# A change to a kernel

A Trainium2 kernel in raw Bass. Each change is traced through the code before it is run; then its result is given, and at the end why.

## The inputs

From the reference program:

~~~python
kernel_name = 'mk_flamingo_gated_d4_seqx_r8_118cc3'
~~~

The reference program's inputs, by name, type and shape:

~~~text
x: float32 [32, 64, 128]
ctx_768: float32 [32, 64, 96]
g_xattn: float32 [4]
g_ffn: float32 [4]
L0_xattn_W_d2v: float32 [128, 96]
L0_xattn_b_d2v: float32 [128]
L0_xattn_W_img: float32 [128, 128]
L0_xattn_b_img: float32 [128]
L0_xattn_W_txt: float32 [128, 128]
L0_xattn_b_txt: float32 [128]
L0_xattn_W_att0: float32 [64, 128]
L0_xattn_b_att0: float32 [64]
L0_xattn_W_att1: float32 [64, 128]
L0_xattn_b_att1: float32 [64]
L0_xattn_W_f1: float32 [512, 256]
L0_xattn_b_f1: float32 [512]
L0_xattn_W_f2: float32 [128, 512]
L0_xattn_b_f2: float32 [128]
L0_ffn_w_gate: float32 [384, 128]
L0_ffn_w_up: float32 [384, 128]
L0_ffn_w_down: float32 [128, 384]
L1_xattn_W_Q: float32 [128, 128]
L1_xattn_W_K: float32 [96, 128]
L1_xattn_W_V: float32 [96, 128]
L1_xattn_W_O: float32 [128, 128]
L1_xattn_ln_lat_g: float32 [128]
L1_xattn_ln_lat_b: float32 [128]
L1_xattn_ln_in_g: float32 [96]
L1_xattn_ln_in_b: float32 [96]
L1_ffn_switch_w: float32 [128, 8]
L1_ffn_switch_b: float32 [8]
L1_ffn_w1: float32 [8, 128, 512]
L1_ffn_b1: float32 [8, 512]
L1_ffn_w2: float32 [8, 512, 128]
L1_ffn_b2: float32 [8, 128]
L2_xattn_Wq: float32 [128, 128]
L2_xattn_bq: float32 [128]
L2_xattn_Wk: float32 [96, 128]
L2_xattn_bk: float32 [128]
L2_xattn_Wv: float32 [96, 128]
L2_xattn_bv: float32 [128]
L2_xattn_Wo: float32 [128, 128]
L2_xattn_bo: float32 [128]
L2_ffn_ln1_g: float32 [128]
L2_ffn_ln1_b: float32 [128]
L2_ffn_attn_w: float32 [128, 128]
L2_ffn_ln2_g: float32 [128]
L2_ffn_ln2_b: float32 [128]
L2_ffn_gate_w: float32 [8, 128]
L2_ffn_gate_proj: float32 [8, 512, 128]
L2_ffn_up_proj: float32 [8, 512, 128]
L2_ffn_down_proj: float32 [8, 128, 512]
L3_xattn_Wq: float32 [128, 1024]
L3_xattn_Wk: float32 [96, 1024]
L3_xattn_Wv: float32 [96, 1024]
L3_xattn_Wo: float32 [1024, 128]
L3_xattn_bo: float32 [128]
L3_ffn_gate_w: float32 [128, 8]
L3_ffn_gate_b: float32 [8]
L3_ffn_w1: float32 [8, 128, 512]
L3_ffn_b1: float32 [8, 512]
L3_ffn_w2: float32 [8, 512, 128]
L3_ffn_b2: float32 [8, 128]
~~~

## The kernel

This version passes the check below. Parts that the changes do not touch are left out, as marked.

~~~python
from contextlib import ExitStack
import numpy as np
import concourse.bass as bass
from concourse import mybir
F32 = mybir.dt.float32
BF16 = mybir.dt.bfloat16
I32 = mybir.dt.int32
U32 = mybir.dt.uint32
ALU = mybir.AluOpType
ACT = mybir.ActivationFunctionType
AX = mybir.AxisListType
RED = bass.bass_isa.ReduceOp
P = 128
B, S, D, C = 32, 64, 128, 96
T = B * S
NT = T // P
NG = B // 4
GT = 4 * S
CH = 512
NC = T // CH
E = 8
F = 512
NF = F // P
I0 = 384
NI = I0 // P
BLK = 32
EPS = 1e-5
TABLE = 14080
ARENA = TABLE + 3 * E * F
MAGIC = 1.5 * 2.0 ** 23
TOPK = {1: 1, 2: 2, 3: 2}
NQ = {l: -(-(TOPK[l] * NT + E - 1) // 4) * 4 for l in TOPK}
QB = {l: sum(NQ[m] for m in TOPK if m < l) for l in TOPK}
HMM = {1: 1, 2: 2, 3: 1}
HB = {l: sum(NQ[m] * HMM[m] for m in TOPK if m < l) for l in TOPK}
KB = {l: sum(TOPK[m] for m in TOPK if m < l) for l in TOPK}
GB = {l: NG * (l - 1) for l in TOPK}
UB = {l: 4 * GB[l] for l in TOPK}
WE = {1: 2 * F + D + NF, 2: 3 * F, 3: 2 * F + D + NF}
UNITS = 4
LAYERS = 4
class Own:
    def __init__(self, eng, sem, default):
        self.eng, self.sem, self.default = eng, sem, default
        self.base, self.n, self.pending = {}, {}, []
    def __call__(self, ins, name=None, by=1):
        name = name or self.default
        ins.then_inc(self.sem(name), by)
        self.add(name, by)
        return ins
    def add(self, name, by):
        self.n[name] = self.n.get(name, 0) + by
        if name not in self.pending:
            self.pending.append(name)
    def wait(self):
        for name in self.pending:
            self.eng.wait_ge(self.sem(name), self.base.get(name, 0) + self.n[name])
        self.pending = []
    def enter(self, i, steps):
        self.outer, self.steps = dict(self.n), steps
        for name, k in steps.items():
            self.base[name] = self.n.get(name, 0) + i * k
            self.n[name] = 0
    def leave(self, turns):
        for name, k in self.steps.items():
            assert self.n[name] == k, (name, self.n[name], k)
            self.n[name] = self.outer.get(name, 0) + turns * k
        self.base, self.pending = {}, list(self.steps)
def flamingo_kernel(nc, a, out, last=8):
    ctx = ExitStack()
    with ctx:
        def sb(name, shape, dt=F32):
            return ctx.enter_context(nc.sbuf_tensor(name, shape, dt))
        sems = {}
        def sem(name):
            if name not in sems:
                sems[name] = ctx.enter_context(nc.semaphore(name))
            return sems[name]
        ps = ctx.enter_context(nc.psum_tensor("ps", [P, 8, CH], F32))
        ident = sb("ident", [P, P])
        identb = sb("identb", [P, P], BF16)
        ones = sb("ones", [1, P])
        headmask = {1: sb("headmask1", [P, 2]), 2: sb("headmask2", [P, 4])}
        gates = sb("gates", [P, 8])
        invcount = sb("invcount", [P, 7])
        before = sb("before", [P, P], BF16)
        onesb = sb("onesb", [P, P], BF16)
        zero = sb("zero", [P, D])
        tile_i = sb("tile_i", [1, max(NQ.values())], I32)
        tile_f = sb("tile_f", [1, max(NQ.values())])
        rank = sb("rank", [P, E])
        x = sb("x", [P, NT, D])
        xh = sb("xh", [P, NT, D])
        xnT = sb("xnT", [P, T])
        ctxT = sb("ctxT", [C, T])
        ctxnT = sb("ctxnT", [C, T])
        bst = sb("bst", [P, NT, 6])
        mv = sb("mv", [P, NT, 2])
        st1 = sb("st1", [P, NT])
        st2 = sb("st2", [P, NT])
        rstd = sb("rstd", [P, NT])
        rstd2 = sb("rstd2", [P, NT])
        arena = sb("arena", [P, ARENA])
        def view(lo, n, p=P):
            return arena[0:p, lo:lo + n]
        W0 = [("d2v", 0, 96), ("img", 96, 128), ("txt", 224, 128), ("att0", 352, 128), ("att1", 480, 128),
              ("f1", 608, 1024), ("f2", 1632, 512)]
        COUNT0 = [P * C, P * P, P * P, P * P, P * P, 512 * 256, 512 * P]
        w0 = sb("w0", [P, 2144])
        q0 = sb("q0", [P, 2144], BF16)
        q0T = sb("q0T", [P, 17, P], BF16)
        wsum = sb("wsum", [P, 7])
        wtot = sb("wtot", [P, 7])
        wscale = sb("wscale", [P, 7])
        whalf = sb("whalf", [P, 7])
        wnhalf = sb("wnhalf", [P, 7])
        bias0 = sb("bias0", [P, 9])
        batt = sb("batt", [P, 2, P])
        bf2 = sb("bf2", [P, P])
        amax = sb("amax", [P, 16])
        amaxp = sb("amaxp", [P, 1])
        amaxg = sb("amaxg", [P, 1])
        iscale = sb("iscale", [P, 1])
        irecip = sb("irecip", [P, 1])
        oscale = sb("oscale", [P, 4])
        wff = sb("wff", [P, 9, P])
        wffs = sb("wffs", [P, 36])
        wffr = sb("wffr", [P, 36])
        wffT = sb("wffT", [P, 9, P])
        WIN = {1: P, 2: P, 3: 1024}
        HEADS = {1: 8, 2: 16, 3: 16}
        wq = {l: sb(f"wq{l}", [P, WIN[l]]) for l in (1, 2, 3)}
        wk = {l: sb(f"wk{l}", [C, WIN[l]]) for l in (1, 2, 3)}
        wv = {l: sb(f"wv{l}", [C, WIN[l]]) for l in (1, 2, 3)}
        wo = {1: sb("wo1", [P, 1, P]), 2: sb("wo2", [P, 1, P]), 3: sb("wo3", [P, 8, P])}
        bqk = sb("bqk", [P, 2])
        rows = sb("rows", [1, 3, P])
        lng = sb("lng", [P, 8])
        gw = {1: sb("gw1", [P, E]), 2: sb("gw2", [P, E]), 3: sb("gw3", [P, E])}
        gwn = sb("gwn", [E, P])
        gb = sb("gb", [1, 2, E])
        attw = sb("attw", [P, P])
        attwT = sb("attwT", [P, P])
        lg = sb("lg", [P, NT, E])
        oh1 = sb("oh1", [P, NT, E])
        oh2 = sb("oh2", [P, NT, E])
        ohb = sb("ohb", [P, NT * E], BF16)
        tmpe = sb("tmpe", [P, NT, E])
        tiles_a = sb("tiles_a", [P, 2 * E])
        tiles_b = sb("tiles_b", [P, 2 * E])
        firstrow = sb("firstrow", [P, E])
        rowf = sb("rowf", [P, NT])
        row = sb("row", [P, 2, NT], U32)
        reached = sb("reached", [1, max(NQ.values()), E])
        expert_f = sb("expert_f", [1, max(NQ.values())])
        expert_of = sb("expert_of", [1, max(NQ.values())], I32)
        v1 = sb("v1", [P, NT])
        v2 = sb("v2", [P, NT])
        v3 = sb("v3", [P, NT])
        sorted_x = nc.dram_tensor("sorted_x", (max(NQ.values()) * P, D), F32, kind="Internal").ap()
        sorted_y = nc.dram_tensor("sorted_y", (max(NQ.values()) * P, D), F32, kind="Internal").ap()
        loads = {}
        N_PAR = {}
        block = ctx.enter_context(nc.Block())
        def table(l):
            return view(TABLE, E * WE[l]).rearrange("p (e n) -> p e n", e=E)
        hT = view(0, 1024).rearrange("p (u f t) -> p u f t", u=2, f=NF)
        sg = view(1024, 1024).rearrange("p (u t) -> p u t", u=2)
        xq = view(2048, 512).rearrange("p (s d) -> p s d", s=4)
        xqT = view(2560, 256).rearrange("p (u t) -> p u t", u=2)
        wst = view(2816, 4 * 3 * F).rearrange("p (s n) -> p s n", s=4)
        yall = view(8960, max(NQ.values()) * D).rearrange("p (q d) -> p q d", d=D)
        ytok = view(8960, 2 * NT * D).rearrange("p (k j d) -> p k j d", k=2, d=D)
        hres = view(0, 2048).rearrange("p (j d) -> p j d", d=D)
        @block.sync
        def _(sp):
            def load(dst, src, s):
                loads[s.name] = loads.get(s.name, 0) + 1
                sp.dma_start(dst, src, allow_slow_non_contiguous=True).then_inc(s, 16)
            xr = a["x"].rearrange("b s d -> (b s) d").rearrange("(j p) d -> p j d", p=P)
            cr = a["ctx_768"].rearrange("b s d -> (b s) d").rearrange("(j p) d -> p j d", p=P)
            load(x[:, :, :], xr, sem("loaded_x"))
            load(view(0, NT * C).rearrange("p (j d) -> p j d", d=C), cr, sem("loaded_ctx"))
            w = sem("loaded_w0")
            load(w0[:, 0:96], a["L0_xattn_W_d2v"], w)
            load(w0[:, 96:224], a["L0_xattn_W_img"], w)
            load(w0[:, 224:352], a["L0_xattn_W_txt"], w)
            for i, nm in enumerate(("L0_xattn_W_att0", "L0_xattn_W_att1")):
                for h in range(2):
                    load(w0[64 * h:64 * h + 64, 352 + 128 * i:480 + 128 * i], a[nm], w)
            load(w0[:, 608:1632].rearrange("p (c n) -> p c n", c=4),
                 a["L0_xattn_W_f1"].rearrange("(c p) n -> p c n", p=P), w)
            load(w0[:, 1632:2144], a["L0_xattn_W_f2"], w)
            def col(v):
                return v.rearrange("(p o) -> p o", o=1)
            for i, nm in enumerate(("b_d2v", "b_img", "b_txt")):
                load(bias0[:, i:i + 1], col(a["L0_xattn_" + nm]), w)
            for i, nm in enumerate(("L0_xattn_b_att0", "L0_xattn_b_att1")):
                for h in range(2):
                    load(bias0[64 * h:64 * h + 64, 3 + i:4 + i], col(a[nm]), w)
                    load(batt[:, i, 64 * h:64 * h + 64], a[nm].rearrange("(o n) -> o n", o=1).partition_broadcast(P), w)
            load(bias0[:, 5:9], a["L0_xattn_b_f1"].rearrange("(f p) -> p f", p=P), w)
            load(bf2[:, :], a["L0_xattn_b_f2"].rearrange("(o n) -> o n", o=1).partition_broadcast(P), w)
            load(gates[:, 0:4], a["g_xattn"].rearrange("(o n) -> o n", o=1).partition_broadcast(P), w)
            load(gates[:, 4:8], a["g_ffn"].rearrange("(o n) -> o n", o=1).partition_broadcast(P), w)
            for i, nm in enumerate(("w_gate", "w_up")):
                load(wff[:, 3 * i:3 * i + 3, :], a["L0_ffn_" + nm].rearrange("(c p) n -> p c n", p=P), sem("loaded_wff"))
            load(wff[:, 6:9, :], a["L0_ffn_w_down"].rearrange("p (c n) -> p c n", c=3), sem("loaded_wff"))
            r = sem("loaded_rest")
# ... lines 210 to 239 left out
            for l in (1, 2, 3):
                if last < 2 * l + 2:
                    continue
                t, par = table(l), sem("loaded_experts")
# ... lines 244 to 263 left out
                def load_tile(i, s_):
                    rows_ = sorted_x[bass.ds((4 * i + s_) * P, P), :] if not isinstance(i, int) else \
                        sorted_x[(4 * i + s_) * P:(4 * i + s_ + 1) * P, :]
                    sp.dma_start(xq[:, s_, :], rows_).then_inc(sem(f"xq_loaded{s_}"), 16)
                def store_tiles(i):
                    sp.wait_ge(sem("y_taken"), QB[l] + 4 * i + 6)
                    if isinstance(i, int):
                        dst, src = sorted_y[4 * i * P:4 * (i + 1) * P, :], yall[:, 4 * i:4 * i + 4, :]
                    else:
                        dst, src = sorted_y[bass.ds(i * 4 * P, 4 * P), :], yall[:, bass.ds(4 * i, 4), :]
                    sp.dma_start(dst.rearrange("(q p) d -> p q d", p=P), src).then_inc(sem("y_stored"), 16)
# ... lines 275 to 315 left out
        NSUB = {1: 2, 2: 4}
# ... lines 317 to 344 left out
        SCALE = {0: 128.0 ** -0.5, 1: 0.25, 2: 8.0 ** -0.5, 3: 0.125}
        CLAMP = 10000.0 / SCALE[2]
        SQRTS = {"one": 1, "two": 2, "both": 2}
        norms = []
        plan = [("one", "ctx"), ("one", "x")]
        if last >= 2: plan += [("one", "x")]
        if last >= 3: plan += [("two", "x")]
        if last >= 4: plan += [("one", "x")]
        if last >= 5: plan += [("one", "x")]
        if last >= 6: plan += [("both", "x"), ("one", "h")]
        if last >= 7: plan += [("one", "x")]
        if last >= 8: plan += [("one", "x")]
        sq_before = [sum(SQRTS[k] for k, _ in plan[:i]) for i in range(len(plan) + 1)]
        @block.gpsimd
        def _(g):
# ... lines 360 to 377 left out
            own.wait()
            own(g.tensor_copy(identb[:, :], ident[:, :]), "constants")
            def sum_rows():
                g.wait_ge(sem("wsum_ready"), 1)
                g.partition_all_reduce(wtot[:, :], wsum[:, :], P, RED.add).then_inc(sem("wtot_ready"), 1)
            sum_rows()
            n_max = 6 + (5 if last >= 2 else 0)
            for k in range(n_max):
                g.wait_ge(sem("amaxp_ready"), k + 1)
                g.partition_all_reduce(amaxg[:, :], amaxp[:, :], P, RED.max).then_inc(sem("amaxg_ready"), 1)
            for l in (1, 2, 3):
                if last < 2 * l + 1:
                    continue
                src = ctxnT if l == 1 else ctxT
# ... lines 392 to 395 left out
                with g.Fori(0, NG) as i:
                    g.wait_ge(sem(f"v_mm_{l}"), 4 * i + 4 if l == 3 else i + 1)
                    g.tensor_copy(ctxs[:, :], src[:, bass.ds(i * GT, GT)]).then_inc(sem("ctx_staged"), 1)
                if last < 2 * l + 2:
                    continue
                if l == 1:
# ... lines 402 to 413 left out
        def _(v):
            own = Own(v, sem, "vec_own")
            k_norm = [0]
            k_max = [0]
            def normalise(src, width, kind, outs, then=None):
# ... lines 419 to 423 left out
                own.wait()
                k = sq_before[k_norm[0]]
                v.tensor_scalar(st1[:, :], mv[:, :, 1], EPS, None, ALU.add).then_inc(sem("var_ready"), 1)
                v.wait_ge(sem("sd_ready"), k + 1)
                own(v.reciprocal(rstd[:, :], st2[:, :]))
                own.wait()
                last_r = rstd
                if kind != "one":
# ... lines 432 to 435 left out
                    v.tensor_scalar(st1[:, :], rstd2[:, :], EPS, None, ALU.add).then_inc(sem("var_ready"), 1)
                    v.wait_ge(sem("sd_ready"), k + 2)
                    own(v.reciprocal(rstd2[:, :], st2[:, :]))
                    own.wait()
# ... lines 440 to 442 left out
                for j in range(NT):
# ... lines 444 to 446 left out
                    v.tensor_scalar(outs[0][:, j, :], src[:, j, :], mv[:, j, 0:1], last_r[:, j:j + 1],
                                    ALU.subtract, ALU.mult).then_inc(sem("norm_ready"), 1)
                k_norm[0] += 1
            def scale_from(parts, floor, levels):
                own.wait()
                v.tensor_reduce(amaxp[:, :], parts, AX.X, ALU.max, apply_absolute_value=True).then_inc(sem("amaxp_ready"), 1)
                k_max[0] += 1
                v.wait_ge(sem("amaxg_ready"), k_max[0])
                if floor == 1e-8:
                    own(v.tensor_scalar(iscale[:, :], amaxg[:, :], floor, 1.0 / levels, ALU.max, ALU.mult))
                else:
                    own(v.tensor_scalar(iscale[:, :], amaxg[:, :], 1.0 / levels, floor, ALU.mult, ALU.max))
                own.wait()
                own(v.reciprocal(irecip[:, :], iscale[:, :]))
                own.wait()
            def quantise(dst, src, scratch):
                own(v.tensor_scalar(scratch, src, irecip[:, 0:1], MAGIC, ALU.mult, ALU.add))
                own.wait()
                own(v.tensor_scalar(dst, scratch, MAGIC, None, ALU.subtract))
            def out_scale(i, w):
                own(v.tensor_tensor(oscale[:, i:i + 1], iscale[:, :], wscale[:, w:w + 1], ALU.mult))
# ... lines 468 to 527 left out
            def chunk_maxima(buf, name, base=0, n=NC):
                for c in range(n):
                    v.wait_ge(sem(name), base + c + 1)
                    own(v.tensor_reduce(amax[:, c:c + 1], buf(c), AX.X, ALU.max, apply_absolute_value=True))
# ... lines 532 to 609 left out
            def add_tiles(name, scalar, banks=(0, 1), base=0):
                for c in range(NC):
                    v.wait_ge(sem(name), c + 1)
                    own(v.scalar_tensor_tensor(x[:, 4 * c:4 * c + 4, :],
                                               ps[:, banks[c % 2], :].rearrange("p (j d) -> p j d", d=D), scalar,
                                               x[:, 4 * c:4 * c + 4, :], ALU.mult, ALU.add), name + "_used")
                own.wait()
            add_tiles("f2_mm", oscale[:, 2:3])
            def finish():
                own.wait()
                v.sem_inc(sem("x_final"), 1)
            if last == 1:
                return finish()
            normalise(x, D, "one", [xh])
# ... lines 624 to 627 left out
            def requantise(buf, name=None):
                own(v.tensor_scalar(buf, buf, irecip[:, 0:1], MAGIC, ALU.mult, ALU.add))
                own.wait()
                own(v.tensor_scalar(buf, buf, MAGIC, iscale[:, 0:1], ALU.subtract, ALU.mult), name)
# ... lines 632 to 667 left out
            add_tiles("down_mm", gates[:, 4:5])
            if last == 2:
                return finish()
            def attention(l):
# ... lines 672 to 692 left out
                def weigh(i, u):
                    n = 2 * sub
                    p_ = t["p"][:, u, 0:w].rearrange("p (n s) -> p n s", s=S)
                    v.wait_ge(sem("s_exp"), UNITS * i + (UB[l] + u + 1))
                    own(v.tensor_reduce(t["sum"][:, u, 0:n], p_, AX.X, ALU.add))
                    own.wait()
                    own(v.reciprocal(t["rec"][:, u, 0:n], t["sum"][:, u, 0:n]))
                    own.wait()
                    v.tensor_tensor(p_, p_, t["rec"][:, u, 0:n].unsqueeze(2).to_broadcast([P, n, S]),
                                    ALU.mult).then_inc(sem("prob"), 1)
# ... lines 703 to 715 left out
                def outputs(i, quartet):
                    v.wait_ge(sem(f"av_mm_{l}"), 2 * i + (quartet + 1))
                    o_ = t["o"].rearrange("p (k h c s) -> p k h c s", k=8, h=2, c=2)
                    for hh in range(2):
                        own(v.tensor_copy(o_[:, 4 * quartet:4 * quartet + 4, hh, 1, :],
                                          ps[:, 5, :].rearrange("p (k h s) -> p k h s", k=4, h=2)[:, :, hh, :]),
                            f"o_half_{l}")
# ... lines 723 to 757 left out
            def one_hot(dst, val, vmax):
                bc = lambda q: q[:, :].unsqueeze(2).to_broadcast([P, NT, E])
                own(v.tensor_reduce(vmax[:, :], val[:, :, :], AX.X, ALU.max))
                own.wait()
                own(v.tensor_tensor(dst[:, :, :], val[:, :, :], bc(vmax), ALU.is_equal))
                own.wait()
                own(v.tensor_tensor(dst[:, :, :], dst[:, :, :], rank[:, :].unsqueeze(1).to_broadcast([P, NT, E]), ALU.mult))
                own.wait()
                own(v.tensor_reduce(v3[:, :], dst[:, :, :], AX.X, ALU.max))
                own.wait()
                own(v.tensor_tensor(dst[:, :, :], dst[:, :, :], bc(v3), ALU.is_equal))
                own.wait()
# ... lines 770 to 834 left out
                def stage(i, s_):
                    e = v.value_load(expert_of[0:1, 4 * i + s_:4 * i + s_ + 1] if isinstance(i, int) else
                                     expert_of[0:1, bass.ds(4 * i + s_, 1)], min_val=0, max_val=E - 1)
                    if not (isinstance(i, int) and 4 * i + s_ < 4):
                        v.wait_ge(sem("y_mm"), 4 * i + (QB[l] + s_ - 3))
                        v.wait_ge(sem("y_taken"), 4 * i + (QB[l] + s_ - 1))
                    v.tensor_copy(wst[:, s_ % 4, 0:WE[l]].unsqueeze(1), table(l)[:, bass.ds(e, 1), :]
                                  ).then_inc(sem("w_staged"), 1)
                def take_output(i, s_):
                    v.wait_ge(sem("y_mm"), 4 * i + (QB[l] + s_ + 1))
                    y = yall[:, 4 * i + s_, :] if isinstance(i, int) else \
                        yall[:, bass.ds(4 * i + s_, 1), :].rearrange("p o d -> p (o d)")
                    src = ps[:, 4 + s_ % 2, 0:P]
                    if l == 2:
                        ins = v.tensor_copy(y, src)
                    else:
                        ins = v.tensor_tensor(y, src, wst[:, s_ % 4, 2 * F:2 * F + D], ALU.add)
                    ins.then_inc(sem("y_taken"), 1)
                def turn(i, first=False, final=False):
                    for s_ in range(4):
                        if not (final and s_ >= 2):
                            stage(i, s_ + 2)
                        if l == 2:
                            v.wait_ge(sem("h_mm"), 8 * i + (HB[l] + 2 * s_ + 2))
                            v.wait_ge(sem("silu_ready"), 4 * i + (s_ + 1))
                            v.tensor_tensor(hT[:, s_ % 2, :, :].rearrange("p f t -> p (f t)"), sg[:, s_ % 2, :], ps[:, 2 + s_ % 2, :], ALU.mult
                                            ).then_inc(sem("gated_ready"), 1)
                        if not (first and s_ == 0):
                            take_output(i, s_ - 1)
# ... lines 864 to 883 left out
            for l in (1, 2, 3):
                normalise(x, D, "two" if l == 1 else "one", [xh])
                v.sem_inc(sem("att_open"), 1)
                attention(l)
                if last == 2 * l + 1:
                    return finish()
                if l != 2:
# ... lines 891 to 901 left out
                experts(l)
                if last == 2 * l + 2:
                    return finish()
        @block.scalar
        def _(s):
            own = Own(s, sem, "act_own")
            k_norm = [0]
            m_tr = [0]
            def deviations(kind="one"):
                for _ in range(SQRTS[kind]):
                    k_norm[0] += 1
                    s.wait_ge(sem("var_ready"), k_norm[0])
                    s.activation(st2[:, :], st1[:, :], ACT.Sqrt).then_inc(sem("sd_ready"), 1)
            def to_feature(dst, w=P, g=None, b=None):
                m = m_tr[0]
                for c in range(NC):
                    s.wait_ge(sem("norm_T"), NC * m + c + 1)
                    o, i_ = dst[0:w, CH * c:CH * c + CH], ps[0:w, c % 2, :]
                    if g is None:
                        ins = s.copy(o, i_)
                    else:
                        ins = s.activation(o, i_, ACT.Identity, bias=b, scale=g)
                    ins.then_inc(sem("norm_feature"), 1)
                m_tr[0] += 1
            s.wait_ge(sem("loaded_w0"), 16 * N_W0)
            s.activation(gates[:, :], gates[:, :], ACT.Tanh).then_inc(sem("gates_ready"), 1)
            for n in range(3):
# ... lines 929 to 931 left out
                if n == 0:
                    own(s.copy(q0T[0:C, 0, :], src[0:C, 0, :]))
                    s.copy(q0T[:, 1:8, :], src[:, 1:8, :]).then_inc(sem("q0T_ready"), 1)
                else:
                    s.copy(q0T[:, 8 * n:8 * n + k, :], src[:, 0:k, :]).then_inc(sem("q0T_ready"), 1)
            for n in range(3):
                k = min(4, 9 - 4 * n)
# ... lines 939 to 947 left out
            def linear(base, name, dst, sc, bi, banks=4):
                for c in range(NC):
                    s.wait_ge(sem("lin0"), base + c + 1)
                    s.activation(dst[:, CH * c:CH * c + CH], ps[:, 4 + c, :], ACT.Identity, bias=bias0[:, bi:bi + 1],
                                 scale=oscale[:, sc:sc + 1]).then_inc(sem(name), 1)
# ... lines 953 to 981 left out
            for n in range(NF * NC):
                f, c = n // NC, n % NC
                s.wait_ge(sem("f1_mm"), n + 1)
                s.activation(h0[:, f, CH * c:CH * c + CH], ps[:, n % 4, :], ACT.Relu, bias=bias0[:, 5 + f:6 + f],
                             scale=oscale[:, 1:2]).then_inc(sem("h0_ready"), 1)
            if last == 1:
                return
            deviations()
            to_feature(xnT)
            for w, buf in ((0, gate0), (1, up0)):
                for n in range(NI * NC):
# ... lines 993 to 995 left out
                    if w == 1 and c == NC - 1:
                        s.wait_ge(sem("gu_quant"), f + 1)
                        s.activation(sig0[:, f, :], gate0[:, f, :], ACT.Sigmoid).then_inc(sem("sig_ready"), 1)
            if last == 2:
                return
            def attention(l):
# ... lines 1002 to 1004 left out
                def expo(i, u):
                    s.wait_ge(sem(f"s_sub_{l}"), UNITS * i + (u + 3))
                    p_ = t["p"][:, u, 0:w]
                    s.activation(p_, p_, ACT.Exp, scale=SCALE[l]).then_inc(sem("s_exp"), 1)
                def probT(i, u):
                    s.wait_ge(sem("pT_mm"), UNITS * i + (UB[l] + u + 1))
                    s.copy(t["pt"][:, u % 2, 0:sub, :], ps[:, 2 + u % 2, 0:sub * P].rearrange("p (h n) -> p h n", n=P)
                           ).then_inc(sem("pT_ready"), 1)
# ... lines 1013 to 1039 left out
                def outputs(i, quartet):
                    s.wait_ge(sem(f"av_mm_{l}"), 2 * i + (quartet + 1))
                    o_ = t["o"].rearrange("p (k h c s) -> p k h c s", k=8, h=2, c=2)
                    for hh in range(2):
                        s.copy(o_[:, 4 * quartet:4 * quartet + 4, hh, 0, :],
                               ps[:, 4, :].rearrange("p (k h s) -> p k h s", k=4, h=2)[:, :, hh, :]
                               ).then_inc(sem(f"o_other_{l}"), 1)
                def narrow(i, u):
                    if l == 3:
                        return
                    s.wait_ge(sem(f"av_mm_{l}"), UNITS * i + (u + 1))
                    for c in range(2):
                        ins = s.copy(t["o"][32 * u:32 * u + 32, 0:GT].rearrange("p (h c s) -> p h c s", h=2, c=2)[:, :, c, :],
                                     ps[32 * c:32 * c + 32, 4 + u % 2, 0:P].rearrange("p (h s) -> p h s", h=2))
                    ins.then_inc(sem(f"o_other_{l}"), 1)
# ... lines 1055 to 1098 left out
                def operand(i, s_):
                    s.wait_ge(sem("xq_T"), 4 * i + (QB[l] + s_ + 1))
                    o, src = xqT[:, s_ % 2, :], ps[:, 6 + s_ % 2, 0:P]
                    if l == 2:
                        ins = s.activation(o, src, ACT.Identity, bias=lng[:, 7:8], scale=lng[:, 6:7])
                    else:
                        ins = s.copy(o, src)
                    ins.then_inc(sem("xqT_ready"), 1)
                def hidden(i, s_):
                    if l == 2:
                        s.wait_ge(sem("h_mm"), 8 * i + (HB[l] + 2 * s_ + 1))
                        s.activation(sg[:, s_ % 2, :], ps[:, s_ % 2, :], ACT.Silu).then_inc(sem("silu_ready"), 1)
                        return
                    b1 = wst[:, s_ % 4, 2 * F + D:2 * F + D + NF]
                    s.wait_ge(sem("h_mm"), 4 * i + (HB[l] + s_ + 1))
                    for f in range(NF):
                        s.activation(hT[:, s_ % 2, f, :], ps[:, s_ % 2, P * f:P * f + P], fn, bias=b1[:, f:f + 1]
                                     ).then_inc(sem("hidden_ready"), 1)
                operand(0, 0)
                turns = NQ[l] // 4
                def turn(i, final=False):
                    for s_ in range(4):
                        if not (final and s_ == 3):
                            operand(i, s_ + 1)
                        hidden(i, s_)
# ... lines 1124 to 1126 left out
            for l in (1, 2, 3):
# ... lines 1128 to 1132 left out
                attention(l)
                if last == 2 * l + 1:
                    return
                if l == 2:
# ... lines 1137 to 1147 left out
                experts(l)
                if last == 2 * l + 2:
                    return
        @block.tensor
        def _(t_):
            pe = t_
            m_tr = [0]
            k_norm = [0]
            def tiles_T(src, w, wait, feature):
                m = m_tr[0]
                for c in range(NC):
                    if c >= 2:
                        pe.wait_ge(sem("norm_feature"), feature + c - 1)
                    for k in range(4):
                        j = 4 * c + k
                        if wait:
                            pe.wait_ge(sem("norm_ready"), NT * k_norm[0] + j + 1)
                        ins = pe.transpose(ps[0:w, c % 2, P * k:P * k + P], src[:, j, :], ident[:, :])
                    ins.then_inc(sem("norm_T"), 1)
                m_tr[0] += 1
                if wait:
                    k_norm[0] += 1
            pe.wait_ge(sem("constants"), 1)
            pe.wait_ge(sem("q0_ready"), 1)
            for n in range(17):
                src = q0[:, 0:96] if n == 0 else q0[:, 96 + 128 * (n - 1):96 + 128 * n]
                o = ps[0:src.shape[1], n // 8, :].bitcast(BF16)[:, P * (n % 8):P * (n % 8) + P]
                ins = pe.transpose(o, src, identb[:, :])
                if n % 8 == 7 or n == 16:
                    ins.then_inc(sem("q0_T"), 1)
            pe.wait_ge(sem("wff_ready"), 1)
            for n in range(9):
                ins = pe.transpose(ps[:, 3 + n // 4, P * (n % 4):P * (n % 4) + P], wff[:, n, :], ident[:, :])
                if n % 4 == 3 or n == 8:
                    ins.then_inc(sem("wff_T"), 1)
            pe.wait_ge(sem("loaded_ctx"), 16)
            pe.wait_ge(sem("q0T_ready"), 3)
            tiles_T(ctok, C, False, 0)
            def bf_tiles_T(src, w, name):
                for j in range(NT):
                    o = ps[0:w, 2 + j // 8, :].bitcast(BF16)[:, P * (j % 8):P * (j % 8) + P]
                    ins = pe.transpose(o, src[:, j, :], identb[:, :])
                    if j % 8 == 7:
                        ins.then_inc(sem(name), 1)
            pe.wait_ge(sem("qctx_ready"), 1)
            bf_tiles_T(qctx, C, "qctx_T")
            pe.wait_ge(sem("qctxT_ready"), 2)
            pe.wait_ge(sem("wffT_ready"), 3)
            for c in range(NC):
                pe.matmul(ps[:, 4 + c, :], q0T[0:C, 0, :], qT[0:C, CH * c:CH * c + CH], start=True, stop=True
                          ).then_inc(sem("lin0"), 1)
            pe.wait_ge(sem("norm_feature"), NC)
            for c in range(NC):
                if c >= 2:
                    pe.wait_ge(sem("norm_feature"), NC + 2 * (c - 1))
                for k in range(4):
                    j = 4 * c + k
                    pe.wait_ge(sem("norm_ready"), j + 1)
                    ins = pe.transpose(ps[0:C, c % 2, P * k:P * k + P], xh[:, j, 0:C], ident[:, :])
                ins.then_inc(sem("norm_T"), 1)
            m_tr[0] = 2
            k_norm[0] = 2
            pe.wait_ge(sem("qtok_ready"), 1)
            bf_tiles_T(qtok, D, "qtok_T")
            pe.wait_ge(sem("qtokT_ready"), 2)
            pe.wait_ge(sem("act0_ready"), NC)
            for c in range(NC):
                pe.matmul(ps[:, 4 + c, :], q0T[:, 2, :], qT[:, CH * c:CH * c + CH], start=True, stop=True
                          ).then_inc(sem("lin0"), 1)
            pe.wait_ge(sem("fused0_ready"), NC)
            pe.wait_ge(sem("qT_ready"), 1)
            for c in range(NC):
                pe.matmul(ps[:, 4 + c, :], q0T[:, 1, :], qT[:, CH * c:CH * c + CH], start=True, stop=True
                          ).then_inc(sem("lin0"), 1)
            pe.wait_ge(sem("act0_ready"), 3 * NC)
            pe.wait_ge(sem("qT_ready"), 2)
            for r in range(2):
                for c in range(NC):
                    if r:
                        pe.wait_ge(sem("kT_ready"), c + 1)
                    pe.matmul(ps[:, c, :], q0T[:, 3 + r, :], qT[:, CH * c:CH * c + CH], start=True, stop=True
                              ).then_inc(sem("lin0"), 1)
                for c in range(NC):
                    if r:
                        pe.wait_ge(sem("ktok_ready"), c + 1)
                    for k in range(4):
                        j = 4 * c + k
                        ins = pe.matmul(ps[:, 4 + c, P * k:P * k + P], qT[:, P * j:P * j + P], q0T[:, 3 + r, :],
                                        start=True, stop=True)
                    ins.then_inc(sem("ktok_mm"), 1)
            pe.wait_ge(sem("kT_ready"), 2 * NC)
            pe.wait_ge(sem("ktok_ready"), 2 * NC)
            for r in range(2):
                if r:
                    pe.wait_ge(sem("fused_ready"), 4)
                for g in range(NG):
                    for c in range(2):
                        for hh in range(2):
                            b = 4 * g + 2 * hh + c
                            n = 2 * (g % 4) + c
                            ins = pe.matmul(ps[64 * hh:64 * hh + 64, g // 4, S * n:S * n + S],
                                            fused[:, S * b:S * b + S], kT[r][:, S * b:S * b + S], start=True, stop=True)
                    if g % 4 == 3:
                        ins.then_inc(sem("s0_mm"), 1)
                for u in range(2):
                    pe.wait_ge(sem("s0_prob"), 2 * r + u + 1)
                    for g in range(4):
                        ins = pe.transpose(ps[:, 2 + u, P * g:P * g + P], prob[:, 512 * u + P * g:512 * u + P * g + P],
                                           ident[:, :])
                    ins.then_inc(sem("pT0_mm"), 1)
                for u in range(2):
                    pe.wait_ge(sem("probT0_ready"), 2 * r + u + 1)
                    for c in range(2):
                        for g in range(4):
                            for hh in range(2):
                                j = 2 * (4 * u + g) + hh
                                n = 2 * g + hh
                                ins = pe.matmul(ps[:, 4 + 2 * u + c, S * n:S * n + S],
                                                ktok[r][64 * c:64 * c + 64, j, :],
                                                probT[64 * c:64 * c + 64, 4 * u + g, 64 * hh:64 * hh + 64],
                                                start=True, stop=True)
                        ins.then_inc(sem("av0_mm"), 1)
            pe.wait_ge(sem("qT_ready"), 3)
            for n in range(NF * NC):
                f, c = n // NC, n % NC
                if n >= 4:
                    pe.wait_ge(sem("h0_ready"), n - 3)
                pe.matmul(ps[:, n % 4, :], q0T[:, 5 + 2 * f, :], qT[:, CH * c:CH * c + CH], start=True, stop=False)
                pe.matmul(ps[:, n % 4, :], q0T[:, 6 + 2 * f, :],
                          qavg[:, 8 * c:8 * c + 8].unsqueeze(2).to_broadcast([P, 8, S]),
                          start=False, stop=True).then_inc(sem("f1_mm"), 1)
            def token_products(name, n, lhsT, rhs):
                for c in range(NC):
                    if c >= 2:
                        pe.wait_ge(sem(name + "_used"), c - 1)
                    for k in range(4):
                        j = 4 * c + k
                        for f in range(n):
                            ins = pe.matmul(ps[:, c % 2, P * k:P * k + P], lhsT(f, j), rhs(f), start=(f == 0),
                                            stop=(f == n - 1))
                    ins.then_inc(sem(name), 1)
            pe.wait_ge(sem("qh_ready"), NF)
            pe.wait_ge(sem("h0_ready"), NF * NC)
            token_products("f2_mm", NF, lambda f, j: qh[:, f, P * j:P * j + P], lambda f: q0T[:, 13 + f, :])
            if last == 1:
                return
            pe.wait_ge(sem("xq_ready"), 1)
            feature = [3 * NC]
            def norm_T():
                tiles_T(xh, D, True, feature[0])
                feature[0] += NC
                pe.wait_ge(sem("norm_feature"), feature[0])
            norm_T()
            for w in range(2):
                for n in range(NI * NC):
                    f, c = n // NC, n % NC
                    if n + w >= 4 or w:
                        pe.wait_ge(sem("gu_ready"), NI * NC * w + n - 3)
                    pe.matmul(ps[:, n % 4, :], wffT[:, 3 * w + f, :], xnT[:, CH * c:CH * c + CH], start=True, stop=True
                              ).then_inc(sem("gu_mm"), 1)
            pe.wait_ge(sem("o_ready"), 1)
            token_products("down_mm", NI, lambda f, j: gate0[:, f, P * j:P * j + P], lambda f: wffT[:, 6 + f, :])
            if last == 2:
                return
            def attention(l):
                t = att(l)
                d = WIN[l] // HEADS[l]
                sub = 4 if l != 1 else 2
                nkk = {1: 2, 2: 4, 3: 4}[l]
                def apart():
                    pe.sem_inc(sem("waited"), 1)
                def at_group(src, i):
                    return src[:, i * GT:i * GT + GT] if isinstance(i, int) else src[:, bass.ds(i * GT, GT)]
                def queries_keys(i):
                    xg = at_group(xnT, i)
                    cg = at_group(ctxnT if l == 1 else ctxT, i)
                    if l != 3:
                        if not (isinstance(i, int) and i == 0):
                            pe.wait_ge(sem(f"x_added_{l}"), i)
                        pe.matmul(ps[:, 6, 0:GT], wq[l][:, :], xg, start=True, stop=True).then_inc(sem(f"q_mm_{l}"), 1)
                        pe.matmul(ps[:, 7, 0:GT], wk[l][:, :], cg, start=True, stop=True).then_inc(sem(f"k_mm_{l}"), 1)
                        return
                    for j in range(4):
                        if j >= 2:
                            pe.wait_ge(sem(f"q_ready_{l}"), 4 * i + (j - 1))
                        for k in range(2):
                            n = 2 * j + k
                            ins = pe.matmul(ps[:, 6 + j % 2, GT * k:GT * k + GT], wq[l][:, P * n:P * n + P], xg,
                                            start=True, stop=True)
                        ins.then_inc(sem(f"q_mm_{l}"), 1)
                    for j in range(4):
                        if j < 2:
                            pe.wait_ge(sem(f"q_ready_{l}"), 4 * i + (j + 3))
                        else:
                            pe.wait_ge(sem(f"k_ready_{l}"), 4 * i + (j - 1))
                        for k in range(2):
                            n = 2 * j + k
                            ins = pe.matmul(ps[:, 6 + j % 2, GT * k:GT * k + GT], wk[l][:, P * n:P * n + P], cg,
                                            start=True, stop=True)
                        ins.then_inc(sem(f"k_mm_{l}"), 1)
                def value_rows(i):
                    pe.wait_ge(sem("ctx_staged"), i + (GB[l] + 1))
                    if l != 3:
                        for hh in range(2):
                            o = ps[:, 7, P * hh:P * hh + P]
                            ins = pe.matmul(o, ctxs[:, P * hh:P * hh + P], wv[l][:, :], start=True, stop=(l == 1))
                            if l == 2:
                                ins = pe.matmul(o, ones[:, :], rows[:, 0, :], start=False, stop=True)
                        ins.then_inc(sem(f"v_mm_{l}"), 1)
                        return
                    for j in range(4):
                        if j == 1:
                            pe.wait_ge(sem(f"x_added_{l}"), i + 1)
                        elif j > 1:
                            pe.wait_ge(sem(f"v_ready_{l}"), 4 * i + (j - 1))
                        hh, half = j // 2, j % 2
                        pe.matmul(ps[:, 7 - j % 2, :], ctxs[:, P * hh:P * hh + P], wv[l][:, 512 * half:512 * half + 512],
                                  start=True, stop=True).then_inc(sem(f"v_mm_{l}"), 1)
                def scores(i, u):
                    pe.wait_ge(sem(f"s_sub_{l}"), UNITS * i + (u + 1))
                    if u == 0:
                        pe.wait_ge(sem(f"q_ready_{l}"), (4 if l == 3 else 1) * (i + 1))
                        pe.wait_ge(sem(f"k_ready_{l}"), nkk * (i + 1))
                    apart()
                    for c in range(2):
                        for hh in range(2):
                            lo = S * (2 * hh + c)
                            if l != 3:
                                r = 32 * u
                                o = ps[64 * hh:64 * hh + 64, u % 2, 0:2 * sub * S]
                                ins = pe.matmul(o.rearrange("p (h c s) -> p h c s", c=2, s=S)[:, :, c, :], t["q"][r:r + 32, 0, lo:lo + S],
                                                t["k"][r:r + 32, :, lo:lo + S], start=True, stop=True)
                            else:
                                r = 64 * (u % 2)
                                for k in range(4):
                                    ch = 4 * (u // 2) + k
                                    ins = pe.matmul(ps[64 * hh:64 * hh + 64, u % 2, S * (2 * k + c):S * (2 * k + c) + S],
                                                    t["q"][r:r + 64, ch, lo:lo + S], t["k"][r:r + 64, ch, lo:lo + S],
                                                    start=True, stop=True)
                    ins.then_inc(sem("s_mm"), 1)
                def turn(i, u):
                    pe.wait_ge(sem("prob"), UNITS * i + (UB[l] + u + 1))
                    for k in range(sub):
                        ins = pe.transpose(ps[:, 2 + u % 2, P * k:P * k + P], t["p"][:, u, P * k:P * k + P], ident[:, :])
                    ins.then_inc(sem("pT_mm"), 1)
                def values(i, u):
                    pe.wait_ge(sem("pT_ready"), UNITS * i + (UB[l] + u + 1))
                    if l != 3:
                        pe.wait_ge(sem(f"o_other_{l}"), UNITS * i + (u + 1))
                        for hh in range(2):
                            for k in range(sub):
                                ins = pe.matmul(ps[0:64, 4 + u % 2, S * hh:S * hh + S],
                                                t["v"][:, 4 * hh + u, 64 * k:64 * k + 64],
                                                t["pt"][:, u % 2, k, S * hh:S * hh + S], start=(k == 0), stop=(k == sub - 1))
                        ins.then_inc(sem(f"av_mm_{l}"), 1)
                        return
                    apart()
                    for c in range(2):
                        r = 64 * c
                        for hh in range(2):
                            for k in range(sub):
                                pt = t["pt"][r:r + 64, u % 2, k, 64 * hh:64 * hh + 64]
                                h = 2 * (4 * (u // 2) + k) + u % 2
                                q = 64 * (u % 2)
                                o = ps[q:q + 64, 4 + c, P * k + S * hh:P * k + S * hh + S]
                                ins = pe.matmul(o, t["v"][r:r + 64, hh, d * h:d * h + d], pt, start=True, stop=True)
                    if u % 2:
                        ins.then_inc(sem(f"av_mm_{l}"), 1)
                def project_out(i):
                    if l != 3:
                        pe.wait_ge(sem(f"o_other_{l}"), UNITS * i + 6)
                    else:
                        pe.wait_ge(sem(f"o_half_{l}"), 4 * i + 4)
                        pe.wait_ge(sem(f"o_other_{l}"), 4 * i + 4)
                    for hh in range(2):
                        o = ps[:, 6, P * hh:P * hh + P]
                        n = WIN[l] // P
                        for k in range(n):
                            lt = t["o"][:, P * hh:P * hh + P] if l != 3 else \
                                t["o"].rearrange("p (k n) -> p k n", k=8)[:, k, P * hh:P * hh + P]
                            ins = pe.matmul(o, lt, wo[l][:, k, :], start=(k == 0), stop=(l == 1 and k == n - 1))
                        if l > 1:
                            ins = pe.matmul(o, ones[:, :], rows[:, l - 1, :], start=False, stop=True)
                    ins.then_inc(sem("att_mm"), 1)
                def group(i, more):
                    value_rows(i)
                    scores(i, 2)
                    turn(i, 1)
                    pe.wait_ge(sem(f"v_ready_{l}"), 4 * i + 4 if l == 3 else i + 1)
                    values(i, 0)
                    scores(i, 3)
                    turn(i, 2)
                    values(i, 1)
                    if more:
                        queries_keys(i + 1)
                        scores(i + 1, 0)
                    turn(i, 3)
                    if l == 3:
                        pe.wait_ge(sem(f"o_half_{l}"), 4 * i + 2)
                        pe.wait_ge(sem(f"o_other_{l}"), 4 * i + 2)
                    values(i, 2)
                    if more:
                        scores(i + 1, 1)
                    values(i, 3)
                    if more:
                        turn(i + 1, 0)
                    project_out(i)
                pe.nop().then_inc(sem(f"v_mm_{l}"), 4 if l == 3 else 1)
                queries_keys(0)
                scores(0, 0)
                scores(0, 1)
                turn(0, 0)
                with pe.Fori(0, NG - 1) as i:
                    group(i, True)
                group(NG - 1, False)
            def experts(l):
                for j in range(NT):
                    o = ps[:, 7, E * j:E * j + E]
                    ins = pe.matmul(o, xnT[:, P * j:P * j + P], gw[l][:, :], start=True, stop=(l == 2))
                    if l != 2:
                        ins = pe.matmul(o, ones[:, :], gb[:, l // 2, :], start=False, stop=True)
                ins.then_inc(sem("logits"), 1)
                pe.wait_ge(sem("choice_ready"), l)
                w = NT * E
                pe.matmul(ps[:, 6, 0:w], before[:, :], ohb[:, :], start=True, stop=False)
                for j in range(1, NT):
                    pe.matmul(ps[:, 6, E * j:w], onesb[:, :], ohb[:, 0:w - E * j], start=False, stop=(j == NT - 1))
                for j in range(NT):
                    ins = pe.matmul(ps[:, 5, 0:E], onesb[:, :], ohb[:, E * j:E * j + E], start=(j == 0), stop=(j == NT - 1))
                ins.then_inc(sem("places_mm"), 1)
                if l == 2:
                    t = table(l)
                    pe.wait_ge(sem("loaded_experts"), 16 * N_PAR[l])
                    for n in range(3 * E):
                        if n >= 4:
                            pe.wait_ge(sem("wexpT_ready"), n - 3)
                        for f in range(NF):
                            lo = F * (n % 3) + P * f
                            ins = pe.transpose(ps[:, n % 4, P * f:P * f + P], t[:, n // 3, lo:lo + P], ident[:, :])
                        ins.then_inc(sem("wexp_T"), 1)
                    pe.wait_ge(sem("wexpT_ready"), 3 * E)
                def load_T(i, s_):
                    pe.wait_ge(sem(f"xq_loaded{s_ % 4}"), 16 * (i + (QB[l] // 4 + s_ // 4 + 1)))
                    pe.transpose(ps[:, 6 + s_ % 2, 0:P], xq[:, s_ % 4, :], ident[:, :]).then_inc(sem("xq_T"), 1)
                def hidden(i, s_):
                    pe.wait_ge(sem("xqT_ready"), 4 * i + (QB[l] + s_ + 1))
                    pe.wait_ge(sem("w_staged"), 4 * i + (QB[l] + s_ + 1))
                    for m in range(2 if l == 2 else 1):
                        for f in range(NF):
                            lo = F * m + P * f
                            ins = pe.matmul(ps[:, 2 * m + s_ % 2, P * f:P * f + P], wst[:, s_ % 4, lo:lo + P],
                                            xqT[:, s_ % 2, :], start=True, stop=True)
                        ins.then_inc(sem("h_mm"), 1)
                def output(i, s_):
                    pe.wait_ge(sem("y_taken"), 4 * i + (QB[l] + s_ + 1))
                    if l == 2:
                        pe.wait_ge(sem("gated_ready"), 4 * i + (s_ + 1))
                    else:
                        pe.wait_ge(sem("hidden_ready"), 16 * i + (4 * s_ + 4 + (0 if l == 1 else 4 * NQ[1])))
                    lo = 2 * F if l == 2 else F
                    for f in range(NF):
                        ins = pe.matmul(ps[:, 4 + s_ % 2, 0:P], hT[:, s_ % 2, f, :], wst[:, s_ % 4, lo + P * f:lo + P * f + P],
                                        start=(f == 0), stop=(f == NF - 1))
                    ins.then_inc(sem("y_mm"), 1)
                def turn(i, first=False, final=False):
                    for s_ in range(4):
                        if not (final and s_ == 3):
                            load_T(i, s_ + 1)
                        hidden(i, s_)
                        if not (first and s_ == 0):
                            output(i, s_ - 1)
                load_T(0, 0)
                turn(0, first=True)
                turns = NQ[l] // 4
                with pe.Fori(1, turns - 1) as i:
                    turn(i)
                turn(turns - 1, final=True)
                output(turns - 1, 3)
            for l in (1, 2, 3):
                norm_T()
                attention(l)
                if last == 2 * l + 1:
                    return
                norm_T()
                if l == 2:
                    pe.transpose(ps[:, 7, 0:P], attw[:, :], ident[:, :])
                    pe.transpose(ps[:, 7, P:P + E], gwn[:, :], ident[0:E, 0:E]).then_inc(sem("prep2_T"), 1)
                    pe.wait_ge(sem("prep2_ready"), 1)
                    for c in range(NC):
                        if c >= 2:
                            pe.wait_ge(sem("hres_ready"), c - 1)
                        for k in range(4):
                            j = 4 * c + k
                            ins = pe.matmul(ps[:, 4 + c % 2, P * k:P * k + P], xnT[:, P * j:P * j + P], attwT[:, :],
                                            start=True, stop=True)
                        ins.then_inc(sem("attw_mm"), 1)
                    norm_T()
                experts(l)
                if last == 2 * l + 2:
                    return
_OUTS = [((B, S, D), "float32")]
def kernel(**inputs):
    import numpy as _np
    import concourse.bacc as _bacc
    from concourse import mybir as _mybir
    from concourse.bass_utils import run_bass_kernel_spmd as _run
    nc = _bacc.Bacc("TRN2", target_bir_lowering=False, num_devices=1)
    arrays, args = {}, {}
    for name, value in inputs.items():
        arr = _np.ascontiguousarray(value)
        arrays[f"in_{name}"] = arr
        args[name] = nc.dram_tensor(f"in_{name}", arr.shape, _mybir.dt.from_np(arr.dtype), kind="ExternalInput").ap()
    shape, dtype = _OUTS[0]
    out = nc.dram_tensor("out_0", shape, _mybir.dt.from_np(_np.dtype(dtype)), kind="ExternalOutput").ap()
    flamingo_kernel(nc, args, out)
    r = _run(nc, [arrays], core_ids=[0])
    return r.results[0]["out_0"]
~~~

## The check

Each version is built for the chip and then run in the instruction-level simulator with its race detector on. The run must end, and the outputs must be finite and agree with the reference within bounds. A version can fail by a data race, a semaphore race, a deadlock, NaN or inf, wrong values, a read of memory that it has not written, or a refusal by the build. The simulator fills memory that was never written with NaN and refuses most reads of bytes that still belong to an earlier tile.

## Change 1, to the kernel above

~~~diff
--- before.py
+++ after.py
@@ -66,7 +66,7 @@
             assert self.n[name] == k, (name, self.n[name], k)
             self.n[name] = self.outer.get(name, 0) + turns * k
         self.base, self.pending = {}, list(self.steps)
-def flamingo_kernel(nc, a, out, last=8):
+def flamingo_kernel(nc, a, out, last=2 * LAYERS):
     ctx = ExitStack()
     with ctx:
         def sb(name, shape, dt=F32):
@@ -1293,6 +1293,10 @@
                 return
             pe.wait_ge(sem("xq_ready"), 1)
             feature = [3 * NC]
+            def warm(n):
+                pe.wait_ge(sem("sd_ready"), sq_before[k_norm[0]] + 1)
+                for _ in range(n):
+                    pe.matmul(ps[:, 3, :], identb[:, :], q0T[:, 1:5, :].rearrange("p a b -> p (a b)"), start=True, stop=True)
             def norm_T():
                 tiles_T(xh, D, True, feature[0])
                 feature[0] += NC
@@ -1524,6 +1528,7 @@
                 turn(turns - 1, final=True)
                 output(turns - 1, 3)
             for l in (1, 2, 3):
+                warm(12)
                 norm_T()
                 attention(l)
                 if last == 2 * l + 1:
~~~

### Trace

1. The hunks in diff order.
   - Hunk 1: the default becomes `last=2 * LAYERS`. No buffer is touched.
   - Hunk 2: it defines `warm(n)` on the tensor queue. This waits on `sd_ready`, then issues n matmuls into `ps[:, 3, :]` reading `identb` and `q0T[:, 1:5, :]`.
   - Hunk 3: `warm(12)` runs before `norm_T()` for l = 1, 2, 3.

2. Hunk 1. `LAYERS = 4` stands at module level above the function, so `last` is 8 as before. `kernel` calls `flamingo_kernel(nc, args, out)`, so every layer still runs.

3. Names and operands. `sq_before` is set in the enclosing function before the tensor block, and `k_norm` is the tensor block's own list.
   - The stationary operand `identb` is [128,128] BF16. The moving operand is 4·128 = 512 BF16 columns, contiguous after the rearrange.
   - The output is 512 fp32 = 2048 bytes, one bank. The Trainium skill's PSUM page allows 512 fp32 columns per matmul, and every matmul has `start=True, stop=True`.

4. Are the operand bytes written? `identb` is copied under "constants", and the tensor queue passes `pe.wait_ge(sem("constants"), 1)` early.
   - Slots 1 to 7 come from `s.copy(q0T[:, 1:8, :], src[:, 1:8, :])` on all 128 partitions.
   - Only slot 0 is limited to C partitions, and 1:5 skips it.
   - `pe.wait_ge(sem("q0T_ready"), 3)` orders the reads. `q0T` is its own SBUF tensor, outside the arena, and no printed line writes it later.

5. Can the new wait hang? Running `plan` by hand gives one, one, one, two, one, one, both (2), one, one, one. So `sq_before` is 0,1,2,3,5,6,7,9,10,11,12.
   - l = 1: `k_norm` was set to 2 and one `norm_T` makes it 3. The wait is 3+1 = 4, the first square root of the "two" norm.
   - l = 2: two more `norm_T` calls make it 5, so the wait is 7.
   - l = 3: three more (attention, "both", "h") make it 8, so the wait is 11.

6. Who supplies those counts? Vector raises `var_ready`, then scalar does the `Sqrt` with `.then_inc(sem("sd_ready"), 1)`. At l = 1 this norm follows `add_tiles("down_mm", gates[:, 4:5])`, whose products the tensor queue has already issued. At l = 2 and 3 it follows `experts(l)`, whose last `output(turns - 1, 3)` is also already issued. The printed lines of the norm ask nothing of the tensor queue before the square root, so no cycle forms. Only scalar increments `sd_ready`, in order, and both waiters use ge on a rising count. No different increment can meet the wait early.

7. Bank 3 before l = 1: is anyone still reading it? Its last use is gate/up product n = 11 of w = 1.
   - The last direct wait in that loop is `gu_ready` at 12+11-3 = 20, leaving four reads unnamed by it.
   - The queue then waits `o_ready`, whose producer lines are left out.
   - Independently, value 4 of `sd_ready` comes from a scalar instruction after all its gate/up work, and from a vector `var_ready` after that engine's residual adds. The skill calls both queues strict FIFO. Whichever engine read bank 3 has finished.

8. Bank 3 before l = 2. Attention 1 used it in `turn` for odd u, read by scalar's `probT`. Each read is followed by `pT_ready`, awaited in `values(i, u)`, including u = 3 of the last group. Experts 1 puts hidden products in banks 0 and 1, outputs in 4 and 5, transposes in 6 and 7. Bank 3 is idle.

9. Bank 3 before l = 3. Experts 2 uses 2·1 + s_%2, so odd slots use bank 3. Vector reads it in the multiply that raises `gated_ready`. `output(turns-1, 3)` waits 4·(turns-1)+4, covering the last odd slot. The weight transposes in `n % 4` are closed by `wexpT_ready` at 3·E = 24. The vector reader is therefore done before `warm`.

10. After the twelve matmuls: does anyone read their result or collide? `norm_T` writes banks 0 and 1, queries and keys use 6 and 7, scores 0 and 1, and bank 3 is next written by `turn(0, 1)`. Both writers are tensor instructions, and the PSUM page says matmuls complete in program order, so the writes land in issue order. Both use 128 rows, so no differing row tiles meet in bank 3. Scalar reads bank 3 only after `pT_mm` of that turn, whose transposes overwrite every column read.

11. `warm` adds no increment, so `norm_T`, `s_mm` and `pT_mm` counts are unchanged, and `k_norm` is only read. The parts of attention, experts and normalise left out cannot be checked line by line.

12. Weighing: no fault is found. The riskiest new access is the write to bank 3 at l = 3 after vector's gated multiply, closed by `pe.wait_ge(sem("gated_ready"), 4 * i + (s_ + 1))`. The expected result is a pass with unchanged values.

Verdict before the run: it passes the check (chance of passing: 95 in 100).

### Result

The version passed the check.

## Why change 1 passed

A near version read memory that it had not written, or went out of bounds:

~~~text
RuntimeError: Attempt to read data for sbuf tensor q0T (id: 33) accessed memory that's partially uninitialized
~~~

From that version to this one:

~~~diff
--- before.py
+++ after.py
@@ -1297,5 +1297,5 @@
                 pe.wait_ge(sem("sd_ready"), sq_before[k_norm[0]] + 1)
                 for _ in range(n):
-                    pe.matmul(ps[:, 3, :], identb[:, :], q0T[:, 0:4, :].rearrange("p a b -> p (a b)"), start=True, stop=True)
+                    pe.matmul(ps[:, 3, :], identb[:, :], q0T[:, 1:5, :].rearrange("p a b -> p (a b)"), start=True, stop=True)
             def norm_T():
                 tiles_T(xh, D, True, feature[0])
@@ -1529,5 +1529,5 @@
                 output(turns - 1, 3)
             for l in (1, 2, 3):
-                warm(20)
+                warm(12)
                 norm_T()
                 attention(l)
~~~

The likeliest break is the operand slice of `warm`. Slot 0 of `q0T` is written only by `own(s.copy(q0T[0:C, 0, :], src[0:C, 0, :]))`, and `C` is 96, so its partitions 96 to 127 stay unwritten. The near version multiplied `q0T[:, 0:4, :]` on all 128 partitions, and the message names `q0T` as "partially uninitialized". The present slice `q0T[:, 1:5, :]` lies within `s.copy(q0T[:, 1:8, :], src[:, 1:8, :])`, which fills all 128 partitions, and `pe.wait_ge(sem("q0T_ready"), 3)` precedes it on the tensor queue. The rule, that unwritten bytes may as a rule not be read, comes from the check and the message. The other differing line, `warm(20)` to `warm(12)`, only changes how often the read repeats.

The write to bank 3 is also ordered. Before l = 2 its last reader is closed by `pT_ready`, before l = 3 by `gated_ready`; before l = 1 `sd_ready` at 4 follows the scalar and vector work in queue order. The next `turn(0, 1)` overwrites the columns that are read, and nothing reads the products of `warm`.

The trace in hindsight. The forecast was right. Step 4 decided it: it saw that slot 0 is limited to C partitions and that 1:5 skips it, the exact point where the near version failed. 

The recount agrees: waits at 4, 7 and 11, and `gu_ready` at 12 + 11 - 3 = 20. The run settles, for the simulator, the open doubts of steps 6, 7 and 11: the left-out lines of `normalise`, the producer of `o_ready`, and the bodies of attention and experts hide no cycle or race. Steps 6 and 7 rested partly on those lines, since the gate and up readers are not all printed. A chip run is not shown (not run).

To carry over. When filler matmuls reuse a resident tensor as an operand, check which partitions of each slot in the slice were written, because a slot filled only to `C` rows cannot be read at full height. Then name the last reader of the bank they overwrite at each call.
